# A change to a kernel

A Trainium2 kernel in raw Bass. Each change is traced through the code before it is run; then its result is given, and at the end why.

## The inputs

From the reference program:

~~~python
kernel_name = 'mk_gnn_preln_d4_gnn_r32_7e534f'
~~~

The reference program's inputs, by name, type and shape:

~~~text
x: float32 [3125, 128]
src: int32 [50000]
dst: int32 [50000]
edge_attr_32: float32 [50000, 32]
edge_attr_64: float32 [50000, 64]
edge_type_5: int32 [50000]
node_type_3: int32 [3125]
L0_gnn_We: float32 [3, 64, 128]
L0_gnn_be: float32 [3, 128]
L0_gnn_W1: float32 [3, 128, 128]
L0_gnn_b1: float32 [3, 128]
L0_gnn_W2: float32 [3, 128, 128]
L0_gnn_b2: float32 [3, 128]
L0_gnn_gamma: float32 [3, 128]
L0_gnn_beta: float32 [3, 128]
L1_gnn_WQ: float32 [5, 128, 128]
L1_gnn_WK: float32 [5, 128, 128]
L1_gnn_WV: float32 [5, 128, 128]
L1_gnn_a_vec: float32 [256]
L2_gnn_W_Q: float32 [3, 8, 16, 16]
L2_gnn_W_K: float32 [3, 8, 16, 16]
L2_gnn_W_V: float32 [3, 8, 16, 16]
L2_gnn_W_edge: float32 [5, 8, 16, 16]
L2_gnn_mu: float32 [8, 5]
L2_gnn_W_out: float32 [128, 128]
L2_gnn_b_out: float32 [128]
L2_gnn_ln1_g: float32 [128]
L2_gnn_ln1_b: float32 [128]
L2_gnn_W1: float32 [128, 512]
L2_gnn_b1: float32 [512]
L2_gnn_W2: float32 [512, 128]
L2_gnn_b2: float32 [128]
L2_gnn_ln2_g: float32 [128]
L2_gnn_ln2_b: float32 [128]
L3_gnn_W1: float32 [128, 288]
L3_gnn_b1: float32 [128]
L3_gnn_W2: float32 [128, 128]
L3_gnn_b2: float32 [128]
L3_gnn_Wu: float32 [128, 128]
L3_gnn_bu: float32 [128]
L3_gnn_gamma: float32 [128]
L3_gnn_beta: float32 [128]
~~~

## The kernel

This version passes the check below. Parts that the changes do not touch are left out, as marked.

~~~python
from contextlib import ExitStack
import numpy as np
import concourse.bass as bass
from concourse import mybir
F32 = mybir.dt.float32
I32 = mybir.dt.int32
BF16 = mybir.dt.bfloat16
U8 = mybir.dt.uint8
ALU = mybir.AluOpType
ACT = mybir.ActivationFunctionType
DVE, PE = mybir.EngineType.DVE, mybir.EngineType.PE
AX = mybir.AxisListType.X
P = 128
N, E, D = 3125, 50000, 128
NBLK = (N + P - 1) // P
NPAD = NBLK * P
LASTROWS = N - (NBLK - 1) * P
EA, EB = 64, 32
NREL, NTYPE, NHEAD = 5, 3, 8
HD = D // NHEAD
# ... lines 21 to 23 left out
NT = -(-((E + NBLK * (P - 1)) // P) // (2 * B)) * 2 * B
# ... lines 25 to 32 left out
G = 400
NG = NPAD // G
# ... lines 35 to 37 left out
T1W = D + 4
EAB = EA + EB
# ... lines 40 to 46 stand in the diff
BIG = 1e30
def build(nc, a, out):
    ctx = ExitStack()
    with ctx:
        def sb(name, shape, dt=F32):
            return ctx.enter_context(nc.sbuf_tensor(name, shape, dt))
        def sem(name):
            return ctx.enter_context(nc.semaphore(name))
# ... lines 55 to 63 left out
        tab2 = dram("table_keys_values", [NPAD * NREL, 2 * D])
        tab3 = dram("table_msg", [NPAD, D])
        ident = sb("ident", [P, P])
# ... lines 67 to 74 left out
        score = sb("score", [P, NT * NHEAD])
        X = sb("X", [P, NBLK, D])
        HA = sb("HA", [P, NBLK * (D + W2N)])
        H, AG = HA[:, 0:NPAD].rearrange("p (b d) -> p b d", b=NBLK), HA[:, NPAD:NBLK * (D + W2N)]
        MX = sb("MX", [P, NBLK, NHEAD])
# ... lines 80 to 83 left out
        TY = sb("TY", [P, NT, NREL], BF16)
# ... lines 85 to 95 left out
        small = sb("small", [P, 4, 64])
        small2 = sb("small2", [P, 4, 64])
        small3 = sb("small3", [P, 4, 64])
        small4 = sb("small4", [P, 4, 64])
        gm = sb("gm", [P, 4, B, 10])
        rz = sb("rz", [B * NHEAD, 4, P])
        sf = sb("sf", [B * NHEAD, 2, P])
        stat = sb("stat", [P, 4, 32])
        lnst = sb("lnst", [P, NBLK, 6])
        pcol = sb("pcol", [P, 2])
        wt = sb("wt", [P, 1300])
        bc = sb("bc", [P, 4, D])
        col = sb("col", [P, 16])
        b2row = sb("b2row", [1, D])
        ps = ctx.enter_context(nc.psum_tensor("ps", [P, 8, 512], F32))
        aren = arena[:, :]
        T = [aren[:, i * NPAD:(i + 1) * NPAD] for i in range(5)]
        slotr = sb("slotr", [P, 2, SC], I32)
        joined = sem("joined")
        dve_ch = sem("dve_chain")
        pn_full, pn_free = sem("node_psum_full"), sem("node_psum_free")
        ln_var, ln_std = sem("variance_ready"), sem("deviation_ready")
# ... lines 118 to 149 stand in the diff
        class Join:
            def __init__(self, eng):
                self.eng, self.n = eng, 0
            def to(self, stage):
                upto = STAGES.index(stage) + 1
                assert upto > self.n, stage
                while self.n < upto:
                    self.n += 1
                    self.eng.drain()
                    self.eng.sem_inc(joined, 1)
                    self.eng.wait_ge(joined, 5 * self.n)
        class Chain:
            def __init__(self, eng, s):
                self.eng, self.s, self.n, self.base = eng, s, 0, 0
            def __call__(self, ins):
                self.n += 1
                ins.then_inc(self.s, 1)
                self.eng.wait_ge(self.s, self.base + self.n)
# ... lines 168 to 204 left out
        def run(eng, stages, of=0, head=0):
# ... lines 206 to 278 left out
        XL = AG[:, 0:NPAD].rearrange("p (b d) -> p b d", b=NBLK)
        Qn = XL
# ... lines 281 to 304 left out
        drow = ear[:, :, :].rearrange("p a c -> p (a c)").bitcast(BF16).rearrange("p (s c) -> p s c", s=4)
        junk = msg[:, 0:2].rearrange("p h j w -> p h j w")[:, :, :, 0:NCODE]
# ... lines 307 to 319 stand in the diff
        oN, nrow = (ohT[:, h].rearrange("p b d -> p (b d)").bitcast(BF16).rearrange("p (u c) -> p u c", u=2) for h in range(2))
        NP = [T[3 + i // 2][:, i % 2 * (NPAD // 2):(i % 2 + 1) * (NPAD // 2)].bitcast(BF16).rearrange("p (b d) -> p b d", b=NBLK) for i in range(3)]
# ... lines 322 to 328 stand in the diff
        densum = psf[:, NPAD:NPAD + NBLK * NHEAD].rearrange("p (b g) -> p b g", b=NBLK)
        in_w = {}
# ... lines 331 to 333 left out
        hid_at, out_at, back_at, xt_at = ([GRP + l * (2 * NG + 2 * GRP) + o for l in range(3)] for o in (0, NG, 2 * NG, 2 * NG + GRP))
        hid_done, scaled_act, xt_done = ([GRP + l * (NG + NA + GRP) + o for l in range(3)] for o in (0, NG, NG + NA))
        FULL0, FREE0 = xt_at[2] + GRP, xt_done[2]
        cent_at = [l * (2 * NBLK - NA) for l in range(3)]
# ... lines 338 to 343 stand in the diff
            return slice(z * 512, min(NPAD, z * 512 + 512)), min(512, NPAD - z * 512)
        HID_BANK, OUT_BANK = (7, 0, 1, 2), (3, 4, 5, 6)
        def blocks_scaled(eng, n, l):
            eng.wait_ge(pn_free, scaled_act[l] + min(n, NA))
            if n > NA:
                eng.wait_ge(cent, scaled_dve[l] + n - NA)
        def per_block(v):
            return v.unsqueeze(2).to_broadcast([P, NBLK, D])
# ... lines 352 to 355 left out
        def _(sp):
            join = Join(sp)
            w = [0]
            def load(dst, src, **how):
                w[0] += 16
                sp.dma_start(dst, src, **how).then_inc(w_in, 16)
            def landed():
                sp.wait_ge(w_in, w[0])
# ... lines 364 to 454 left out
            for b in range(NBLK):
                sp.wait_ge(rows_rdy, b + 1)
# ... lines 457 to 459 left out
            for k in range(NB):
                sp.wait_ge(qa.gath[k % 4], 16 * B * (k // 4 + 1))
                if k >= 4:
                    sp.wait_ge(rel_out[k % 4], 16 * (k // 4))
                sp.dma_start(vals[k], vdeep[:, k % DEEP].rearrange("p j d -> p (j d)")).then_inc(rel_out[k % 4], 16)
            sp.wait_ge(dve_made, gm_set)
            for h in range(NHEAD):
                s = slice(h * HD, (h + 1) * HD)
# ... lines 468 to 492 stand in the diff
            join.to("tr_values")
# ... lines 494 to 621 left out
        def _(dve):
# ... lines 623 to 626 left out
            def tt(o, x, y, op):
                return V.tensor_tensor(o, x, y, op)
            def norm(src, dst, relu=False, gb=False):
                for _ in norm_parts(src, dst, relu, gb):
                    pass
# ... lines 632 to 835 left out
            def feature_sums():
                dve.wait_ge(bn_done, NBLK * (norms[0] + 1))
                m0, v0, m1, v1 = (lnst[:, :, c] for c in (1, 2, 4, 5))
                mean, var, gap = (stat[:, q, 0:NBLK] for q in (0, 1, 2))
                ch(tt(mean, m0, m1, ALU.add))
                ch(tt(gap, m0, m1, ALU.subtract))
                ch(tt(var, v0, v1, ALU.add))
                ch(tt(gap, gap, gap, ALU.mult))
                ch(V.scalar_tensor_tensor(var, gap, D / 4, var, ALU.mult, ALU.add))
                ch(V.tensor_scalar(var, var, 1.0 / D, LN_EPS, ALU.mult, ALU.add))
                norms[0] += 1
                dve.sem_inc(ln_var, 1)
                ch(V.tensor_scalar(mean, mean, 0.5, None, ALU.mult))
            def inverse_deviation():
                dve.wait_ge(ln_std, norms[0])
                ch(V.reciprocal(stat[:, 3, 0:NBLK], stat[:, 2, 0:NBLK]))
                dve.sem_inc(rstd_set, 1)
# ... lines 853 to 889 left out
            def rel_features():
# ... lines 891 to 902 left out
                for z in range(GRP):
                    at, n = turned_group(z)
# ... lines 905 to 919 left out
            def split(parts, src, rest):
                ch(V.tensor_copy(parts[0], src))
                ch(tt(rest, src, parts[0], ALU.subtract))
                ch(V.tensor_copy(parts[1], rest))
                ch(tt(parts[2], rest, parts[1], ALU.subtract))
# ... lines 925 to 956 left out
            dve.sem_inc(dve_made, 1)
            ch(V.memset(FR[:, 0:1], 0.0))
            dve.wait_ge(pe_made, sc_turned)
# ... lines 960 to 965 left out
            dve.sem_inc(dve_made, 1)
            dve.wait_ge(act_made, seg_exp)
# ... lines 968 to 971 left out
            dve.sem_inc(dve_made, 1)
# ... lines 973 to 978 stand in the diff
            dve.wait_ge(pe_made, seg_back)
            split([FDP[:, i] for i in range(3)], ps[:, 1:3, 0:NT], FDR)
            for i in range(3):
                for w in range(2):
                    ch(tt(GM[:, :, i, w * NREL:(w + 1) * NREL], TY[:, :, :], FDP[:, i, w, :].unsqueeze(2).to_broadcast([P, NT, NREL]), ALU.mult))
            dve.sem_inc(dve_made, 1)
            def segment_onehots(t):
                if t.late(4):
                    dve.wait_ge(qs2["sums"], t.n - 3)
                tt(ohb[:, t.s4], iota_b[:, :].unsqueeze(1).to_broadcast([P, B, P]),
                   dlb[:, bass.ds(t.k * B, B)].unsqueeze(2).to_broadcast([P, B, P]), ALU.is_equal).then_inc(qs2["onehot"], 1)
# ... lines 990 to 1011 left out
            for b0 in range(0, NBLK, 5):
                _, at = nc.values_load_multi_w_load_instructions(
# ... lines 1014 to 1033 left out
            def pair_logits(t):
# ... lines 1035 to 1037 left out
                got = ps[:, 7, 0:2 * B * 6 * NREL].rearrange("p (j c r) -> p j c r", j=2 * B, c=6)
# ... lines 1039 to 1043 left out
                dve.sem_inc(qa["picked"], 1)
# ... lines 1045 to 1051 left out
                dve.sem_inc(qa["logits"], 1)
# ... lines 1053 to 1056 left out
            def pair_weights(t):
                dve.wait_ge(qa["exp"], t.i + 1)
                if t.late(4):
                    dve.wait_ge(qa["onehot"], t.n - 3)
# ... lines 1061 to 1076 stand in the diff
                dve.wait_ge(resets_in[t.s4], t.u * 16 + 16)
                if t.late(2):
                    dve.wait_ge(qm["back"], t.n - 1)
                V.tensor_tensor_scan(sf[:, t.h, :], rz[:, t.s4, :], ps[0:B * NHEAD, 4 + t.h, 0:P], 0.0, ALU.add, ALU.max).then_inc(qm["scanned"], 1)
            def end_onehots(t):
                if t.late(4):
                    dve.wait_ge(qm["sums"], t.n - 3)
                tt(oh[:, t.s4], iota_n[:, :].unsqueeze(1).to_broadcast([P, B, P]),
                   dl_end[:, bass.ds(t.k * B, B)].unsqueeze(2).to_broadcast([P, B, P]), ALU.is_equal).then_inc(qm["onehot"], 1)
            def max_dst_onehots(t):
# ... lines 1087 to 1090 left out
                V.tensor_scalar(oT[:, t.h, 0], drow[:, t.s4], iota_p, None, ALU.is_equal).then_inc(qm["onehotT"], 1)
            def acc_max(n):
                def body(t):
# ... lines 1094 to 1096 left out
                    got = ps[:, 6 + t.h, 0:B * w].rearrange("p (j c) -> p j c", j=B)
# ... lines 1098 to 1105 left out
                    yield from accumulate(qm, t, into(MX, n), lambda j: cand[:, j, :], ALU.max)
                return body
            def acc_pair(q, agg, w):
                def body(t):
# ... lines 1110 to 1142 stand in the diff
                ch_tr.start(t.k)
                s = small3[:, t.s4, 0:B * NHEAD]
# ... lines 1145 to 1154 left out
                dve.sem_inc(qm["scores"], 1)
# ... lines 1156 to 1225 left out
            dve.sem_inc(dve_made, 1)
            def mp_dst_onehots(t):
# ... lines 1228 to 1231 left out
                V.tensor_scalar(oN[:, t.h], nrow[:, t.h], iota_p, None, ALU.is_equal).then_inc(qp["onehotT"], 1)
            def mp_add(t):
                dve.wait_ge(qp.gath[t.s4], t.u * (16 * B) + 16 * B)
                dve.wait_ge(qp["node"], t.n + 1)
                if t.late(2):
                    dve.wait_ge(qp["relu"], t.n - 1)
# ... lines 1238 to 1246 left out
        def _(act):
            join = Join(act)
            A = nc.scalar
# ... lines 1250 to 1256 stand in the diff
            def turned(dst):
# ... lines 1258 to 1268 stand in the diff
                A.activation(stat[:, 2, 0:NBLK], stat[:, 1, 0:NBLK], ACT.Sqrt).then_inc(ln_std, 1)
            act.wait_ge(cnt_rdy, NBLK + 2)
            for b in range(NBLK):
                A.activation(cum[:, b, :], cum[:, b, :], ACT.Identity, bias=off[0:EP, b:b + 1]).then_inc(moved_by, 1)
            join.to("slots")
            root()
            def relu(q):
                def body(t):
# ... lines 1277 to 1279 left out
                    A.activation(msg[:, t.s4, :, 0:D], mraw[:, t.h], ACT.Relu).then_inc(q["relu"], 1)
                return body
            def attrs_out(t):
# ... lines 1283 to 1285 left out
                A.activation(eato[:, t.h, :], ps[0:EAB, 4, :], ACT.Copy).then_inc(qs["attr_sb"], 1)
                act.wait_ge(qs["attr_sb"], t.n + 1)
                act.dma_start(eat[bass.ds(t.k, 1), :, :].rearrange("a p c -> p (a c)"), eato[:, t.h, :]).then_inc(rout[t.h], 16)
            def copy_rows():
                act.wait_ge(pe_made, rows_turned)
                for w in range(2):
                    A.activation(row16[:, w].rearrange("p g s -> p (g s)"), ps[0:GT, 4 + w, :], ACT.Copy).then_inc(act_made, 1)
                A.activation(keyR, ps[0:GT, 6, :], ACT.Copy).then_inc(act_made, 1)
                act.wait_ge(pe_made, ends_turned)
                A.activation(ENDE, ps[:, 7, 0:NT], ACT.Copy).then_inc(act_made, 1)
            for l in range(3):
                if l == 1:
                    copy_rows()
                if l == 0:
# ... lines 1300 to 1303 left out
                    for z in range(GRP):
                        at, n = turned_group(z)
# ... lines 1306 to 1320 left out
                for z in range(GRP):
                    at, n = turned_group(z)
# ... lines 1323 to 1351 left out
            A.activation(XR, XR, ACT.Exp).then_inc(act_made, 1)
            act.wait_ge(dve_made, comb_in)
            A.activation(NM[:, 0:NREL, :], NM[:, 0:NREL, :], ACT.Exp)
            A.activation(NM[:, 2 * NREL:3 * NREL, :], NM[:, 2 * NREL:3 * NREL, :], ACT.Exp).then_inc(act_made, 1)
            def att_in(t):
                if t.late(4):
                    act.wait_ge(qa["onehotT"], t.n - 3)
                act.dma_start(drow[:, t.s4], slotrow[1:2, bass.ds(t.k * B, B), :].rearrange("w t s -> w (t s)")
                              .to_broadcast([P, B * P])).then_inc(drin[t.s4], 16)
            def att_exp(t):
# ... lines 1362 to 1364 left out
                A.activation(small4[:, t.s4, 2 * B:4 * B], small4[:, t.s4, 0:2 * B], ACT.Exp).then_inc(qa["exp"], 1)
            def weighted_onehots(t):
# ... lines 1367 to 1369 left out
                for j in range(B):
                    ins = A.activation(oh[:, t.s4, j, :], oh[:, t.s4, j, :], ACT.Copy, scale=w[:, j:j + 1])
                ins.then_inc(qa["onehot"], 1)
            def rel_values_back(t):
                act.wait_ge(rel_out[t.s4], t.u * 16 + 16)
                if t.late(4):
# ... lines 1376 to 1384 stand in the diff
                    act.wait_ge(q["turned"], n + 1)
                    if t.has(2):
# ... lines 1387 to 1408 stand in the diff
                if t.late(4):
                    act.wait_ge(qm["sums"], t.n - 3)
                A.activation(gm[:, t.s4, :, 0:NHEAD], ps[:, t.h, 0:B * NHEAD].rearrange("p (j g) -> p j g", j=B), ACT.Copy).then_inc(qm["picked"], 1)
            def max_rows_in(t):
                if t.late(4):
                    act.wait_ge(qm["onehotT"], t.n - 3)
                act.dma_start(drow[:, t.s4], slotrow[1:2, bass.ds(t.k * B, B), :].rearrange("w t s -> w (t s)")
                              .to_broadcast([P, B * P])).then_inc(drin[t.s4], 16)
            run(act, [(7, picked), (0, max_rows_in)])
            join.to("tr_zero")
            def tr_exp(t):
# ... lines 1420 to 1422 left out
                A.activation(msg[:, t.s4, :, D:W2N], small3[:, t.s4, 0:B * NHEAD].rearrange("p (j g) -> p j g", j=B), ACT.Exp).then_inc(qt["exp"], 1)
            def tr_rows_in(t):
                if t.late(4):
                    act.wait_ge(qt["onehotT"], t.n - 3)
                act.dma_start(drow[:, t.s4], slotrow[1:2, bass.ds(t.k * B, B), :].rearrange("w t s -> w (t s)")
                              .to_broadcast([P, B * P])).then_inc(drin[t.s4], 16)
# ... lines 1429 to 1455 left out
            def mp_rows_in(t):
                if t.late(2):
                    act.wait_ge(qp["onehotT"], t.n - 1)
                act.dma_start(nrow[:, t.h], slotrow[1:2, bass.ds(t.k * B, B), :].rearrange("w t s -> w (t s)")
                              .to_broadcast([P, B * P])).then_inc(drin[t.s4], 16)
            run(act, [(0, mp_rows_in), (4, relu(qp))])
            join.to("mp")
# ... lines 1463 to 1472 stand in the diff
            product(T[1], ACT.Relu, col[:, 0:1])
            join.to("mp_updT")
            turned(T[2])
# ... lines 1476 to 1479 left out
        def _(pe):
            join = Join(pe)
            M = nc.tensor
# ... lines 1483 to 1489 stand in the diff
                for g in range((NBLK + 3) // 4):
                    s = group()
                    for j in range(min(4, NBLK - 4 * g)):
                        o = ps[:, s, j * P:(j + 1) * P] if cols is None else ps[0:1, s, j * P:(j + 1) * P]
                        ins = M.transpose(o, src(4 * g + j), ident[:, :])
                    ins.then_inc(pn_full, 1)
            def turn_all(t):
                turn(lambda b: t[:, b, :])
            def product(*terms):
                for g in range(NG):
                    s = group()
                    for n, (w, x) in enumerate(terms):
                        ins = M.matmul(ps[:, s, 0:G], w, x[:, g * G:(g + 1) * G], start=(n == 0), stop=(n == len(terms) - 1))
                    ins.then_inc(pn_full, 1)
# ... lines 1504 to 1651 left out
            def value_products(t):
# ... lines 1653 to 1657 left out
                if b >= 2:
                    pe.wait_ge(rows_rdy, b - 1)
                M.matmul(ps[:, s, :], hb, wt[:, RELW:RELW + 512], start=True, stop=True)
                M.matmul(ps[:, s + 1, 0:D], hb, wt[:, RELW + 512:RELW + NREL * D], start=True, stop=True).then_inc(vt_ps, 1)
            run(pe, [(2, lookups), (0, value_products)], head=HEADK)
            pe.wait_ge(dve_made, sc_set)
            for g in range(NG4):
                ins = M.transpose(ps[0:GT, 0, g * P:(g + 1) * P], S_[:, g * GT:(g + 1) * GT], ident[:, :])
            ins.then_inc(pe_made, 1)
            pe.wait_ge(dve_made, seg_set)
# ... lines 1668 to 1670 left out
            ins.then_inc(pe_made, 1)
            pe.wait_ge(dve_made, gm_set)
            def segment_sums(t):
# ... lines 1674 to 1678 left out
                    ins = M.matmul(ps[:, 3 + t.h, o:o + 9 * NREL], ohb[:, t.s4, j, :],
                                   GM[:, bass.ds(t.k * B + j, 1), :, :].rearrange("p a i c -> p (a i c)"), start=True, stop=True)
# ... lines 1681 to 1690 stand in the diff
                    M.matmul(ps[:, 6, 512 - w:512], iota_b[:, :], KP[:, :, :].rearrange("p i c -> p (i c)")[:, 0:w], start=False, stop=False)
            def att_lookups(t):
# ... lines 1693 to 1708 left out
                ins.then_inc(qa["sums"], 1)
                keep_busy(6, 368)
# ... lines 1711 to 1720 stand in the diff
                    if t.has(2):
                        pe.wait_ge(q["onehotT"], count(t) - 1)
                    for j in range(B):
                        ins = M.transpose(ps[:, t.h, j * P:(j + 1) * P], buf[:, t.s4 % buf.shape[1], j, :], ident[:, :])
                    ins.then_inc(q["turned"], 1)
                return body
            def turn_scores(t):
# ... lines 1728 to 1730 left out
                M.transpose(ps[0:B * NHEAD, 4 + t.h, 0:P], small3[:, t.s4, 0:B * NHEAD], ident[:, :]).then_inc(qm["rows"], 1)
            def turn_maxima(t):
# ... lines 1733 to 1735 left out
                pe.sem_inc(pe_go, 1)
                M.transpose(ps[:, t.h, 0:B * NHEAD], sf[:, t.h, :], ident[0:B * NHEAD, 0:B * NHEAD]).then_inc(qm["back"], 1)
# ... lines 1738 to 1755 left out
            def node_rows(q, rhs, out_of, count, free):
                def body(t):
                    pe.wait_ge(q["onehotT"], count(t) + 1)
                    if t.has(2):
                        pe.wait_ge(q[free], t.n - 1)
# ... lines 1761 to 1765 left out
            def rows_at(v, w):
                return lambda b: v[:, bass.ds(b, 1), 0:w].rearrange("p a w -> p (a w)")
# ... lines 1768 to 1798 stand in the diff
                    pe.wait_ge(qt["picked"], t.n)
                blocks = blocks_of(pe, PE, t)
                for j in range(B):
                    ins = M.matmul(ps[:, 7, j * 3 * NHEAD:(j + 1) * 3 * NHEAD], oT[:, t.h, 0, j * P:(j + 1) * P],
                                   MXP[:, bass.ds(blocks[j], 1), :, :].rearrange("p a i g -> p (a i g)"), start=True, stop=True)
                ins.then_inc(qt["node"], 1)
            def tr_into(t):
                pe.wait_ge(qt["onehot"], t.n + 1)
                pe.wait_ge(qt["messages"], t.n + 1)
                pe.sem_inc(pe_go, 1)
                blocks = blocks_of(pe, PE, t)
                for j in range(B):
                    M.matmul(psf[:, bass.ds(blocks[j] * D, D)], oh[:, t.s4, j, :], msg[:, t.s4, j, 0:D], start=False, stop=False)
                    ins = M.matmul(psf[:, bass.ds(blocks[j] * NHEAD + NPAD, NHEAD)], oh[:, t.s4, j, :], msg[:, t.s4, j, D:W2N],
                                   start=False, stop=False)
                ins.then_inc(qt["sums"], 1)
                keep_busy(9, 176)
# ... lines 1816 to 1823 stand in the diff
            join.to("tr_meanT")
            product((wt[:, 0:D], T[1]))
            join.to("tr_mixT")
# ... lines 1827 to 1840 left out
            for g in range((NBLK + 3) // 4):
# ... lines 1842 to 1845 left out
                ins.then_inc(pn_full, 1)
# ... lines 1847 to 1900 left out
~~~

## The check

Each version is built for the chip and then run in the instruction-level simulator with its race detector on. The run must end, and the outputs must be finite and agree with the reference within bounds. A version can fail by a data race, a semaphore race, a deadlock, NaN or inf, wrong values, a read of memory that it has not written, or a refusal by the build. The simulator fills memory that was never written with NaN and refuses most reads of bytes that still belong to an earlier tile.

## Change 1, to the kernel above

~~~diff
--- before.py
+++ after.py
@@ -40,7 +40,6 @@
 W2N = D + NHEAD
 LN_EPS = 1e-5
 GRP = (NBLK + 3) // 4
-QV_EVACS = 3 * GRP + NG
 NA = 18
 CHUNKS = ((0, 9), (9, 18), (18, NBLK))
 RELW, RELV = 1300 - NREL * D, 1300 - NREL * D - 2 * NREL
@@ -118,32 +117,30 @@
         w_in = sem("weights_in")
         t_out = sem("table_out")
         pool_go, pe_go = (sem(f"{e}_waits_passed") for e in ("pool", "pe"))
-        rows_rdy, vals_rdy = sem("rel_rows_ready"), sem("key_rows_ready")
+        rows_rdy = sem("rel_rows_ready")
         rows_out = [sem(f"rel_rows_out{h}") for h in range(2)]
         keys_out = [sem(f"key_rows_out{h}") for h in range(2)]
         rows_ch = sem("records_chain")
         rank_sem, trs_sem = sem("places_chain"), sem("tr_score_chain")
         bn_done = sem("feature_statistics")
-        outs_set, cent, rstd_set = sem("layer_out_set"), sem("rows_centred"), sem("inverse_deviation_set")
+        outs_set, cent, rstd_set = sem("layer_out_set"), sem("node_rows_set"), sem("inverse_deviation_set")
         resets_in = [sem(f"reset_rows_in{h}") for h in range(4)]
         dve_made, pe_made, act_made = sem("dve_made"), sem("pe_made"), sem("act_made")
-        (x_padded, h_ready, slot_fields, ends_set, ends_taken, relv_set, kq_set, sc_set, seg_in, seg_set, gm_set, comb_in, mr_set, elu_in, node_parts) = range(1, 16)
+        (x_padded, h_ready, slot_fields, ends_set, ends_taken, relv_set, kq_set, sc_set, seg_in, seg_set, gm_set, comb_in, mr_set, node_parts) = range(1, 15)
         (rows_turned, ends_turned, relv_ps, kq_ps, sc_turned, seg_back, rel_sums, tr_sums) = range(1, 9)
-        (dst_rows, src_rows, key_rows, ends_copied, seg_exp, comb_exp, elu_exp) = range(1, 8)
+        (dst_rows, src_rows, key_rows, ends_copied, seg_exp, comb_exp) = range(1, 7)
         rowsd_out = sem("slot_rows_out")
         rel_in = [sem(f"rel_values_in{h}") for h in range(4)]
         rel_out = [sem(f"rel_values_out{h}") for h in range(4)]
         drin = [sem(f"dst_rows_in{h}") for h in range(4)]
         srin = [sem(f"lookup_rows_in{h}") for h in range(4)]
-        kw_ps = sem("key_rows_in_psum")
         values_in = [sem(f"slot_values_in{h}") for h in range(4)]
         values_out = [sem(f"slot_values_out{h}") for h in range(4)]
         weight_set, vt_ps = sem("att_weight_set"), sem("value_rows_in_psum")
         nt_ps, nt_free = sem("node_terms_in_psum"), sem("node_terms_taken")
         STAGES = (["slots", "records"]
-                  + ["rel_vectors", "rel_out"]
-                  + ["tr_clear", "tr_weights", "tr_masked", "tr_T", "tr_keysT", "tr_qv", "tr_keys", "tr_values",
-                     "trA", "tr_zero", "trB", "tr_mean", "tr_meanT", "tr_mixT", "tr_mix", "tr_norm1", "tr_norm1T",
+                  + ["rel_vectors", "tr_values"]
+                  + ["tr_zero", "trB", "tr_mean", "tr_meanT", "tr_mixT", "tr_mix", "tr_norm1", "tr_norm1T",
                      "tr_hiddenT", "tr_ffT", "tr_ff", "tr_out"]
                   + ["mp_weights", "mp_T", "mp_node", "mp_table", "mp", "mp_sumT", "mp_msgT", "mp_updT", "mp_upd",
                      "mp_out"])
@@ -307,13 +304,16 @@
         psf = ps[:, :, :].rearrange("p b c -> p (b c)")
         relsum = psf[:, 0:NPAD].rearrange("p (b d) -> p b d", b=NBLK)
         T3 = [t.rearrange("p (b d) -> p b d", b=NBLK) for t in T]
-        WK_o, WE = 768, score[:, 0:NREL * D]
+        WK_o, WE = 768, score[:, NT:NT + NREL * D]
         WQV = wt[:, 0:NTYPE * 2 * D].rearrange("p (t c) -> p t c", t=NTYPE)
         WKb = wt[:, WK_o:WK_o + NTYPE * D].rearrange("p (t c) -> p t c", t=NTYPE)
         WEb = WE.rearrange("p (t c) -> p t c", t=NREL)
-        ntype_i = small2[:, 1, 0:NBLK].bitcast(I32)
-        ntype_f = small3[:, 1, 0:NBLK]
-        muv = small[:, 0, 0:NHEAD * NREL]
+        muv = small2[:, 2, 0:NHEAD * NREL]
+        TROW, types = T[3], T[4][:, 0:N].bitcast(I32)
+        MXT = aren[:, 0:2 * NTYPE * 512].rearrange("p (s t c) -> p s t c", s=2, t=NTYPE)
+        kTr = aren[:, NPAD:NPAD + 1024].rearrange("p (s c) -> p s c", s=2)
+        zero_b, any_b = b2row[0:1, :].bitcast(BF16)[0:1, 0:P], TY[0:1, 0:104, :].rearrange("p t r -> p (t r)")[0:1, 0:512]
+        Xf = X[:, :, :].rearrange("p b d -> p (b d)")
         flat_ring, flat_msg = (v[:, :, :, :].rearrange("p a b d -> p (a b d)") for v in (ring, msg))
         QB = [v[:, 0:NPAD // 2].bitcast(BF16).rearrange("p (b d) -> p b d", b=NBLK) for v in (flat_ring, flat_msg, AG)]
         q_rest = mraw[:, :, :, :].rearrange("p a b d -> p (a b d)")[:, 0:5 * D].rearrange("p (b d) -> p b d", b=5)
@@ -322,7 +322,7 @@
         n_rest = T3[4][:, NBLK - 4:NBLK, :]
         NED = T[2][0:GT, 0:NG4 * (P + 1)].rearrange("p (g s) -> p g s", g=NG4)
         RSD = T[2][0:GT, 1024:1024 + NG4 * P].rearrange("p (g s) -> p g s", g=NG4)
-        kwb = T[0][:, 0:2 * NREL * D].rearrange("p (h r d) -> p h r d", h=2, r=NREL)
+        kwb = aren[:, NPAD + 1024:NPAD + 1024 + 8 * NREL * D].rearrange("p (s j c) -> p s j c", s=2, j=4)
         kvring = aren[:, NPAD:NPAD + 4 * B * 2 * D].rearrange("p (s j w) -> p s j w", s=4, j=B)
         MXP = T[3][:, 0:NBLK * 3 * NHEAD // 2].bitcast(BF16).rearrange("p (b i g) -> p b i g", b=NBLK, i=3)
         mx_rest = T[3][:, 2 * NPAD // 4:2 * NPAD // 4 + NBLK * NHEAD].rearrange("p (b g) -> p b g", b=NBLK)
@@ -338,6 +338,41 @@
         added_at = cent_at[2] + NBLK
         h_at = cent_at[2] + 2 * NBLK
         scaled_dve = [cent_at[0] + NBLK, cent_at[1] + NBLK, h_at + NBLK]
+        kept_at = scaled_dve[2] + NBLK - NA
+        elu_at = kept_at + GRP
+        hr_at = elu_at + GRP
+        hs_dve, hs_act = hr_at + NBLK, FREE0 + 2 * GRP
+        def group_blocks(z):
+            return range(4 * z, min(NBLK, 4 * z + 4))
+        def group_units(z):
+            return range(2 * z, min(-(-NBLK // 2), 2 * z + 2))
+        def unit_blocks(u):
+            return range(2 * u, min(NBLK, 2 * u + 2))
+        def table_counts():
+            full, free, made = {}, {}, {}
+            f, a, d = FULL0, hs_act + NA, hs_dve + NBLK - NA
+            for i in range(GRP + 2):
+                if i < GRP:
+                    f, d = f + 1, d + NTYPE
+                    full["x", i], made["x", i] = f, d
+                if 0 <= i - 1 < GRP:
+                    f, a = f + 1, a + 1
+                    full["k", i - 1], free["k", i - 1] = f, a
+                    for u in group_units(i - 1):
+                        f, a = f + 1, a + 1
+                        full["qv", u], free["qv", u] = f, a
+                if i >= 2:
+                    for b in group_blocks(i - 2):
+                        f, a = f + 1, a + 1
+                        full["e", b], free["e", b] = f, a
+                    f, d = f + 1, d + 1
+                    full["e4", i - 2], made["e4", i - 2] = f, d
+            return full, free, made, f, a, d
+        full, free, made, FULL1, FREE1, DVE1 = table_counts()
+        def h_scaled(eng, n):
+            eng.wait_ge(pn_free, hs_act + min(n, NA))
+            if n > NA:
+                eng.wait_ge(cent, hs_dve + n - NA)
         def out_block(b):
             return ps[:, b // 4, b % 4 * D:b % 4 * D + D]
         def turned_group(z):
@@ -468,25 +503,25 @@
                 load(WQV[s, :, h * HD:(h + 1) * HD], a["L2_gnn_W_Q"][:, h].rearrange("t d f -> d t f"))
                 load(WQV[s, :, D + h * HD:D + (h + 1) * HD], a["L2_gnn_W_V"][:, h].rearrange("t d f -> d t f"))
                 load(WKb[s, :, s], a["L2_gnn_W_K"][:, h].rearrange("t d f -> d t f"))
-            join.to("tr_clear")
             for h in range(NHEAD):
                 s = slice(h * HD, (h + 1) * HD)
                 load(WEb[s, :, s], a["L2_gnn_W_edge"][:, h].rearrange("t d f -> d t f"))
             load(muv, a["L2_gnn_mu"].rearrange("h r -> (h r)").rearrange("(a c) -> a c", a=1).to_broadcast([P, NHEAD * NREL]))
-            load(ntype_i[:, 0:NBLK - 1], a["node_type_3"][0:(NBLK - 1) * P].rearrange("(b p) -> p b", p=P),
-                 allow_slow_non_contiguous=True)
-            load(ntype_i[0:LASTROWS, NBLK - 1:NBLK], a["node_type_3"][(NBLK - 1) * P:N].rearrange("(p a) -> p a", a=1))
+            sp.wait_ge(dve_made, mr_set)
+            load(types, a["node_type_3"].rearrange("(a n) -> a n", a=1).to_broadcast([P, N]))
+            in_w["tr"] = w[0]
             landed()
-            join.to("tr_keysT")
             t2b = tab2.rearrange("(b p r) (w d) -> b p r w d", p=P, r=NREL, w=2)
-            for b in range(NBLK):
-                sp.wait_ge(pn_free, FREE0 + QV_EVACS + b + 1)
-                sp.dma_start(t2b[b][:, :, 1, :], T3[4][:, b, :].unsqueeze(1).to_broadcast([P, NREL, D])).then_inc(t_out, 16)
-            join.to("tr_qv")
-            t2v = tab2.rearrange("(b p r) (w d) -> b p r w d", p=P, r=NREL, w=2)
-            for b in range(NBLK):
-                sp.wait_ge(vals_rdy, 2 * (b + 1))
-                sp.dma_start(t2v[b][:, :, 0, :], kwb[:, b % 2]).then_inc(keys_out[b % 2], 16)
+            for z in range(GRP + 1):
+                if z < GRP:
+                    for b in group_blocks(z):
+                        sp.wait_ge(pn_free, free["qv", b // 2])
+                        sp.dma_start(t2b[b][:, :, 1, :], T3[4][:, b, :].unsqueeze(1).to_broadcast([P, NREL, D])).then_inc(t_out, 16)
+                if z:
+                    for b in group_blocks(z - 1):
+                        sp.wait_ge(pn_free, free["e", b])
+                        sp.wait_ge(cent, made["e4", z - 1])
+                        sp.dma_start(t2b[b][:, :, 0, :], kwb[:, (z - 1) % 2, b % 4, :].rearrange("p (r d) -> p r d", r=NREL)).then_inc(keys_out[b % 2], 16)
             sp.wait_ge(keys_out[0], 16 * 13)
             sp.wait_ge(keys_out[1], 16 * 12)
             sp.wait_ge(t_out, 16 * (7 + NBLK))
@@ -973,6 +1008,7 @@
             for h in range(2):
                 dve.wait_ge(rows_out[h], 16 * (13 - h))
             ch(V.memset(wt[:, 0:WK_o + NTYPE * D], 0.0))
+            ch(V.memset(WE, 0.0))
             dve.wait_ge(act_made, ends_copied)
             ch(V.memset(GM[:, :, 1:3, 2 * NREL:3 * NREL], 0.0))
             ch(tt(GM[:, :, 0, 2 * NREL:3 * NREL], TY[:, :, :], ENDE.unsqueeze(2).to_broadcast([P, NT, NREL]), ALU.mult))
@@ -1061,16 +1097,57 @@
                 tt(small[:, t.s4, 0:2 * B], small4[:, t.s4, 2 * B:4 * B], small3[:, t.s4, 1:4 * B:2], ALU.mult).then_inc(weight_set, 1)
                 yield
             run(dve, [(6, weights), (5, onehots(qa["plain"], qa["sums"], oh)), (4, logits), (2, dst_onehots)])
+            ch(V.memset(gm[:, :, :, NHEAD:NHEAD + 1], 1.0))
+            ch(V.memset(MX[:, :, :], -BIG))
+            ch(V.memset(TROW[:, N:NPAD], -1.0))
+            dve.wait_ge(w_in, in_w["tr"])
+            ch(V.tensor_copy(TROW[:, 0:N], types))
+            for r in range(NREL):
+                own_r = WEb[:, r, :].rearrange("p (h d) -> p h d", h=NHEAD)
+                ch(V.scalar_tensor_tensor(own_r, own_r, float(HD) ** -0.5,
+                                          muv.rearrange("p (h r) -> p h r", h=NHEAD)[:, :, r:r + 1].to_broadcast([P, NHEAD, HD]), ALU.mult, ALU.mult))
             dve.wait_ge(pe_made, rel_sums)
-            neg = T3[0]
-            ch(V.tensor_scalar(neg, relsum, 0.0, None, ALU.min))
-            dve.sem_inc(dve_made, 1)
-            ch(V.tensor_scalar(T3[1], relsum, 0.0, -1.0, ALU.max, ALU.add))
-            ch(tt(X[:, :, :], X[:, :, :], T3[1], ALU.add))
-            dve.wait_ge(act_made, elu_exp)
-            ch(tt(X[:, :, :], X[:, :, :], neg, ALU.add))
-            norm(X[:, :, :], H[:, :, :], relu=True)
-            join.to("rel_out")
+            for z in range(GRP):
+                at, n = turned_group(z)
+                dve.wait_ge(pn_free, FREE0 + z + 1)
+                V.scalar_tensor_tensor(Xf[:, at], ps[:, z, 0:n], 0.0, Xf[:, at], ALU.max, ALU.add).then_inc(cent, 1)
+            for z in range(GRP + 1):
+                if z < GRP:
+                    at, n = turned_group(z)
+                    dve.wait_ge(pn_free, FREE0 + GRP + z + 1)
+                    dve.wait_ge(cent, kept_at + z + 1)
+                    V.scalar_tensor_tensor(Xf[:, at], T[0][:, at], -1.0, Xf[:, at], ALU.add, ALU.add).then_inc(cent, 1)
+                if z:
+                    dve.wait_ge(cent, elu_at + z)
+                    for b in group_blocks(z - 1):
+                        V.bn_stats(lnst[:, b, :], X[:, b, :]).then_inc(bn_done, 1)
+            feature_sums()
+            for b in range(NBLK):
+                V.tensor_scalar(H[:, b, :], X[:, b, :], stat[:, 0, b:b + 1], 0.0, ALU.subtract, ALU.max).then_inc(cent, 1)
+                if b == 5:
+                    inverse_deviation()
+            for b in range(NA, NBLK):
+                dve.wait_ge(cent, hr_at + b + 1)
+                V.tensor_scalar(H[:, b, :], H[:, b, :], stat[:, 3, b:b + 1], None, ALU.mult).then_inc(cent, 1)
+            for i in range(GRP + 2):
+                if i < GRP:
+                    at, n = turned_group(i)
+                    dve.wait_ge(pn_full, full["x", i])
+                    if i >= 2:
+                        dve.wait_ge(pn_full, full["qv", group_units(i - 2)[-1]])
+                    for t in range(NTYPE):
+                        V.scalar_tensor_tensor(MXT[:, i % 2, t, 0:n], TROW[:, at], float(t), ps[:, i % 2, 0:n], ALU.is_equal, ALU.mult).then_inc(cent, 1)
+                z = i - 2
+                if z >= 0:
+                    b0, nz = 4 * z, len(group_blocks(z))
+                    dve.wait_ge(pn_free, free["qv", group_units(z)[-1]])
+                    split([v[:, b0:b0 + nz, :] for v in QB], Qn[:, b0:b0 + nz, :], q_rest[:, 0:nz, :])
+                    dve.wait_ge(pn_full, full["e4", z])
+                    if z >= 2:
+                        for h in range(2):
+                            dve.wait_ge(keys_out[h], 16 * 2 * (z - 1))
+                    V.tensor_copy(kwb[:, z % 2, 0:nz, 4 * D:], ps[:, 7, 0:nz * D].rearrange("p (j d) -> p j d", j=nz)).then_inc(cent, 1)
+            dve.wait_ge(cent, DVE1)
             ch_acc = Steps(dve, qm["ch_acc"], 2)
             def scan_max(t):
                 dve.wait_ge(qm["rows"], t.n + 1)
@@ -1110,33 +1187,6 @@
                     dve.wait_ge(q["sums"], t.n + 1)
                     yield from accumulate(q, t, into(agg, w), lambda j: ps[:, 4 + 2 * t.h + j // 2, (j % 2) * 256:(j % 2) * 256 + w])
                 return body
-            ch(V.memset(WE, 0.0))
-            ch(V.memset(gm[:, :, :, NHEAD:NHEAD + 1], 1.0))
-            ch(V.memset(ntype_i, 0))
-            ch(V.memset(MX[:, :, :], -BIG))
-            join.to("tr_weights")
-            ch(V.tensor_scalar(muv, muv, float(HD) ** -0.5, None, ALU.mult))
-            ch(V.tensor_copy(ntype_f, ntype_i))
-            for t, o in ((0, T3[3]), (1, T3[4]), (2, XL)):
-                ch(V.tensor_scalar(stat[:, t, 0:NBLK], ntype_f, float(t), None, ALU.is_equal))
-                ch(tt(o, H[:, :, :], per_block(stat[:, t, 0:NBLK]), ALU.mult))
-            join.to("tr_masked")
-            join.to("tr_keysT")
-            for b0 in range(0, NBLK, 5):
-                dve.wait_ge(pn_free, FREE0 + QV_EVACS + b0 + 5)
-                split([v[:, b0:b0 + 5, :] for v in QB], Qn[:, b0:b0 + 5, :], q_rest)
-            join.to("tr_qv")
-            for b in range(NBLK):
-                for part, r0, nr in ((0, 0, 4), (1, 4, 1)):
-                    dve.wait_ge(kw_ps, 2 * b + part + 1)
-                    if b >= 2:
-                        dve.wait_ge(keys_out[b % 2], 16 * (b // 2))
-                    for r in range(r0, r0 + nr):
-                        ins = tt(kwb[:, b % 2, r, :].rearrange("p (h d) -> p h d", h=NHEAD),
-                                 ps[:, 4 + 2 * (b % 2) + part, (r - r0) * D:(r - r0 + 1) * D].rearrange("p (h d) -> p h d", h=NHEAD),
-                                 muv.rearrange("p (h r) -> p h r", h=NHEAD)[:, :, r:r + 1].to_broadcast([P, NHEAD, HD]), ALU.mult)
-                    ins.then_inc(vals_rdy, 1)
-            dve.wait_ge(vals_rdy, 2 * NBLK)
             join.to("tr_values")
             ch_tr = Steps(dve, trs_sem, 3)
             def tr_score(t):
@@ -1250,7 +1300,7 @@
             pn = [0]
             norms = [0]
             def evac(dst, func, bias=0.0, n=1, width=None):
-                act.wait_ge(pn_full, FULL0 + pn[0] + 1)
+                act.wait_ge(pn_full, FULL1 + pn[0] + 1)
                 src = ps[:, 2 * (pn[0] % 2), 0:width]
                 A.activation(dst, src, func, bias=bias).then_inc(pn_free, 1)
                 pn[0] += 1
@@ -1258,11 +1308,11 @@
                 for g in range((NBLK + 3) // 4):
                     n = min(4, NBLK - 4 * g) * P
                     evac(dst[:, g * 512:g * 512 + n], ACT.Copy, width=n)
-                act.wait_ge(pn_free, FREE0 + pn[0])
+                act.wait_ge(pn_free, FREE1 + pn[0])
             def product(dst, func, bias):
                 for g in range(NG):
                     evac(dst[:, g * G:(g + 1) * G], func, bias, width=G)
-                act.wait_ge(pn_free, FREE0 + pn[0])
+                act.wait_ge(pn_free, FREE1 + pn[0])
             def root():
                 norms[0] += 1
                 act.wait_ge(ln_var, norms[0])
@@ -1376,9 +1426,40 @@
                     act.wait_ge(qa["sums"], t.n - 3)
                 act.dma_start(ring[:, t.s4, :, 0:D], vals[bass.ds(t.k, 1)].rearrange("a p (j d) -> p (a j) d", j=B)).then_inc(rel_in[t.s4], 16)
             run(act, [(0, att_in), (7, weighted_onehots), (5, att_exp), (5, rel_values_back)])
-            act.wait_ge(dve_made, elu_in)
-            A.activation(T3[0], T3[0], ACT.Exp).then_inc(act_made, 1)
+            act.wait_ge(pe_made, rel_sums)
+            for z in range(GRP):
+                at, n = turned_group(z)
+                A.activation(T[0][:, at], ps[:, z, 0:n], ACT.Relu, scale=-1.0).then_inc(pn_free, 1)
+            for z in range(GRP):
+                at, n = turned_group(z)
+                act.wait_ge(pn_free, FREE0 + z + 1)
+                A.activation(T[0][:, at], T[0][:, at], ACT.Exp, scale=-1.0).then_inc(pn_free, 1)
             root()
+            act.wait_ge(rstd_set, 5)
+            for b in range(NA):
+                act.wait_ge(cent, hr_at + b + 1)
+                A.activation(H[:, b, :], H[:, b, :], ACT.Copy, scale=stat[:, 3, b:b + 1]).then_inc(pn_free, 1)
+            for i in range(1, GRP + 2):
+                z = i - 1
+                if z < GRP:
+                    at, n = turned_group(z)
+                    act.wait_ge(pn_full, full["k", z])
+                    A.activation(kTr[:, z % 2, 0:n], ps[:, 2, 0:n], ACT.Copy).then_inc(pn_free, 1)
+                    for u in group_units(z):
+                        nu = len(unit_blocks(u))
+                        act.wait_ge(pn_full, full["qv", u])
+                        got = ps[:, 3 + u % 2, 0:nu * 2 * D].rearrange("p (b w d) -> p b w d", b=nu, w=2)
+                        A.activation(Qn[:, 2 * u:2 * u + nu, :], got[:, :, 0, :], ACT.Copy)
+                        A.activation(T3[4][:, 2 * u:2 * u + nu, :], got[:, :, 1, :], ACT.Copy).then_inc(pn_free, 1)
+                z = i - 2
+                if z >= 0:
+                    if z >= 2:
+                        for h in range(2):
+                            act.wait_ge(keys_out[h], 16 * 2 * (z - 1))
+                    for b in group_blocks(z):
+                        act.wait_ge(pn_full, full["e", b])
+                        A.activation(kwb[:, z % 2, b % 4, 0:4 * D], ps[:, 5 + b % 2, :], ACT.Copy).then_inc(pn_free, 1)
+            act.wait_ge(pn_free, FREE1)
             def onehotT(q, count):
                 def body(t):
                     n = count(t)
@@ -1387,22 +1468,6 @@
                         act.wait_ge(q["node"], n - 1)
                     A.activation(ohT[:, t.h], ps[:, t.h, :].rearrange("p (j d) -> p j d", j=B), ACT.Copy).then_inc(q["onehotT"], 1)
                 return body
-            join.to("rel_out")
-            join.to("tr_masked")
-            turned(T[0])
-            turned(T[1])
-            turned(T[2])
-            join.to("tr_T")
-            product(T[3], ACT.Copy, 0.0)
-            join.to("tr_keysT")
-            assert pn[0] == QV_EVACS
-            for b in range(NBLK):
-                act.wait_ge(pn_full, FULL0 + pn[0] + 1)
-                s = 2 * (pn[0] % 2)
-                A.activation(Qn[:, b, :], ps[:, s, 0:D], ACT.Copy)
-                A.activation(T3[4][:, b, :], ps[:, s, D:2 * D], ACT.Copy).then_inc(pn_free, 1)
-                pn[0] += 1
-            act.wait_ge(pn_free, FREE0 + pn[0])
             join.to("tr_values")
             def picked(t):
                 act.wait_ge(qm["back"], t.n + 1)
@@ -1463,10 +1528,10 @@
             turned(T[3])
             for g in range((NBLK + 3) // 4):
                 n = min(4, NBLK - 4 * g) * P
-                act.wait_ge(pn_full, FULL0 + pn[0] + 1)
+                act.wait_ge(pn_full, FULL1 + pn[0] + 1)
                 A.activation(T[4][0:1, g * 512:g * 512 + n], ps[0:1, 2 * (pn[0] % 2), 0:n], ACT.Copy).then_inc(pn_free, 1)
                 pn[0] += 1
-            act.wait_ge(pn_free, FREE0 + pn[0])
+            act.wait_ge(pn_free, FREE1 + pn[0])
             join.to("mp_sumT")
             product(T[0], ACT.Copy, 0.0)
             join.to("mp_msgT")
@@ -1483,7 +1548,7 @@
             pn = [0]
             def group():
                 if pn[0] >= 2:
-                    pe.wait_ge(pn_free, FREE0 + pn[0] - 1)
+                    pe.wait_ge(pn_free, FREE1 + pn[0] - 1)
                 pn[0] += 1
                 return 2 * ((pn[0] - 1) % 2)
             def turn(src, cols=None):
@@ -1681,10 +1746,8 @@
                 ins.then_inc(qs2["sums"], 1)
             run(pe, [(1, segment_sums)])
             pe.wait_ge(qs2["copied"], NB)
-            any_row = X[0:1, 0:4, :].rearrange("p b d -> p (b d)")
             for z in range(7):
-                n = 512
-                M.matmul(ps[:, z, 0:n], b2row[0:1, :], any_row[:, 0:n], start=True, stop=False)
+                M.matmul(ps[:, z, :], zero_b, any_b, start=True, stop=False)
             pe.wait_ge(dve_made, mr_set)
             def keep_busy(n, w):
                 for _ in range(n):
@@ -1711,10 +1774,9 @@
             keep_busy(14, 368)
             run(pe, [(8, att_sums), (3, att_lookups)])
             for z in range(7):
-                n = 512
-                ins = M.matmul(ps[:, z, 0:n], b2row[0:1, :], any_row[:, 0:n], start=False, stop=True)
+                ins = M.matmul(ps[:, z, :], zero_b, any_b, start=False, stop=True)
             ins.then_inc(pe_made, 1)
-            join.to("rel_out")
+            pe.wait_ge(w_in, in_w["tr"])
             def turn_onehot(q, count, made="onehot", buf=oh):
                 def body(t):
                     pe.wait_ge(q[made] if made else onehot_tr, count(t) + 1)
@@ -1768,31 +1830,48 @@
             own = lambda t: t.n
             def pair(w):
                 return lambda t, j: ps[:, 4 + 2 * t.h + j // 2, (j % 2) * 256:(j % 2) * 256 + w]
-            join.to("tr_masked")
-            turn_all(T3[3])
-            turn_all(T3[4])
-            turn_all(XL)
-            join.to("tr_T")
-            product(*[(WKb[:, t, :], T[t]) for t in range(NTYPE)])
-            join.to("tr_keysT")
-            for b in range(NBLK):
-                s = group()
-                for t in range(NTYPE):
-                    ins = M.matmul(ps[:, s, 0:2 * D], T[t][:, b * P:(b + 1) * P], WQV[:, t, :], start=(t == 0), stop=(t == NTYPE - 1))
-                ins.then_inc(pn_full, 1)
-            join.to("tr_qv")
-            for b in range(NBLK):
-                kb, s = T[3][:, b * P:(b + 1) * P], 4 + 2 * (b % 2)
-                if b >= 2:
-                    pe.wait_ge(vals_rdy, 2 * (b - 1))
-                M.matmul(ps[:, s, :], kb, WE[:, 0:512], start=True, stop=True).then_inc(kw_ps, 1)
-                M.matmul(ps[:, s + 1, 0:D], kb, WE[:, 512:NREL * D], start=True, stop=True).then_inc(kw_ps, 1)
+            for i in range(GRP + 2):
+                if i < GRP:
+                    h_scaled(pe, min(NBLK, 4 * i + 4))
+                    if i >= 2:
+                        pe.wait_ge(cent, made["x", i - 2])
+                    for b in group_blocks(i):
+                        ins = M.transpose(ps[:, i % 2, (b % 4) * P:(b % 4) * P + P], H[:, b, :], ident[:, :])
+                    ins.then_inc(pn_full, 1)
+                z = i - 1
+                if 0 <= z < GRP:
+                    at, n = turned_group(z)
+                    pe.wait_ge(cent, made["x", z])
+                    if z:
+                        pe.wait_ge(pn_free, free["k", z - 1])
+                    for t in range(NTYPE):
+                        ins = M.matmul(ps[:, 2, 0:n], WKb[:, t, :], MXT[:, z % 2, t, 0:n], start=(t == 0), stop=(t == NTYPE - 1))
+                    ins.then_inc(pn_full, 1)
+                    for u in group_units(z):
+                        if u >= 2:
+                            pe.wait_ge(pn_free, free["qv", u - 2])
+                        for b in unit_blocks(u):
+                            for t in range(NTYPE):
+                                ins = M.matmul(ps[:, 3 + u % 2, (b % 2) * 2 * D:(b % 2) * 2 * D + 2 * D], MXT[:, z % 2, t, (b % 4) * P:(b % 4) * P + P],
+                                               WQV[:, t, :], start=(t == 0), stop=(t == NTYPE - 1))
+                        ins.then_inc(pn_full, 1)
+                z = i - 2
+                if z >= 0:
+                    pe.wait_ge(pn_free, free["k", z])
+                    for b in group_blocks(z):
+                        if b >= 2:
+                            pe.wait_ge(pn_free, free["e", b - 2])
+                        M.matmul(ps[:, 5 + b % 2, :], kTr[:, z % 2, (b % 4) * P:(b % 4) * P + P], WE[:, 0:512], start=True, stop=True).then_inc(pn_full, 1)
+                    if z:
+                        pe.wait_ge(cent, made["e4", z - 1])
+                    for b in group_blocks(z):
+                        ins = M.matmul(ps[:, 7, (b % 4) * D:(b % 4) * D + D], kTr[:, z % 2, (b % 4) * P:(b % 4) * P + P], WE[:, 512:NREL * D], start=True, stop=True)
+                    ins.then_inc(pn_full, 1)
             join.to("tr_values")
             run(pe, [(8, max_sums), (2, max_lookups), (4, turn_scores), (6, turn_maxima)])
             join.to("tr_zero")
             for z in range(7):
-                n = 512
-                M.matmul(ps[:, z, 0:n], b2row[0:1, :], wt[0:1, 0:n], start=True, stop=False)
+                M.matmul(ps[:, z, :], zero_b, any_b, start=True, stop=False)
             def tr_lookups(t):
                 pe.wait_ge(qt["onehotT"], t.n + 1)
                 if t.late(1):
@@ -1816,8 +1895,7 @@
             keep_busy(28, 176)
             run(pe, [(6, tr_into), (3, tr_lookups)])
             for z in range(7):
-                n = 512
-                ins = M.matmul(ps[:, z, 0:n], b2row[0:1, :], wt[0:1, 0:n], start=False, stop=True)
+                ins = M.matmul(ps[:, z, :], zero_b, any_b, start=False, stop=True)
             ins.then_inc(pe_made, 1)
             join.to("tr_mean")
             turn_all(T3[0])
~~~

### Trace

1. The diff, hunk by hunk.
 - Constants and stages: `QV_EVACS`, `vals_rdy`, `kw_ps`, `elu_in`, `elu_exp` go; the stages from `tr_clear` to `tr_qv`, `rel_out` and `trA` go.
 - Views: `WE` moves to `score[:, NT:NT+640]`, `muv` to `small2[:,2]`; `TROW`=T[3], `types`=T[4], `MXT`, `kTr`, a larger `kwb`, `zero_b`, `any_b` are new.
 - Counting: `kept_at`, `elu_at`, `hr_at`, `hs_dve`, `hs_act` and `table_counts` for `pn_full`, `pn_free`, `cent`.
 - SP: weight loads earlier; table rows leave per group of four blocks on `t_out` and `keys_out[b % 2]`.
 - DVE: early `WE` memset; ELU and norm by group; masked transposes into `MXT`; split; last 128 columns of `kwb`.
 - Old DVE masking block removed. ACT: Relu/Exp, scaling, evacuations; `evac` rebased to `FREE1`/`FULL1`.
 - PE: bf16 zero matmuls; a pipelined table loop over banks 0 to 7.

2. Space and overlap of the arena. NBLK=25, NPAD=3200, GRP=7. `MXT` spans 0..3072, inside T[0]. `kTr` spans 3200..4224. `kwb` spans 4224..4224+5120=9344, below T[3] at 9600. T[0] also holds the ELU scratch: DVE reads `T[0][:, at]` in the kept loop and writes `MXT` later on the same engine, after waits `dve.wait_ge(cent, elu_at + z)` for every group. ACT's Exp writes are covered by `FREE0 + GRP + z + 1`. No overlap remains.

3. Zero matmuls. `b2row` is [1,128] fp32, so its bf16 view has 256 elements and `[0:P]` fits. `TY` is bf16, and 104*5=520 covers 512. Both operands are bf16, one partition; the product is zero as long as `b2row` is zero, which the previous fp32 form needed too, and `TY` is finite since the printed multiplies read it. The initial contents of both stand in left-out lines.

4. Loads into new homes. Does anyone write `WE` out of order? `ch(V.memset(WE, 0.0))` precedes the `sem_inc(dve_made)` that SP meets with `wait_ge(dve_made, gm_set)`. The loads follow, and DVE scales after `dve.wait_ge(w_in, in_w["tr"])`. That target is the full total of loads issued, and `landed()` follows before any later load, so no partial count is met. Whether attention uses `score[:, NT:]` or `small2[:,2]` is in left-out lines; printed weights use `small`, `small3`, `small4`.

5. ELU. ACT computes relu(-x) from bank z, increments `pn_free`; DVE waits `FREE0 + z + 1` before reading bank z, so two engines do not share a bank. exp(-relu(-x)) - 1 plus max(x,0) is ELU. `cent` counts: `kept_at = scaled_dve[2] + 7` is the end of the layer counts, then 7, 7, 25, 7 increments, matching `elu_at`, `hr_at`, `hs_dve`, and the table's start at `hs_dve + 7`. The value 5 in `wait_ge(rstd_set, 5)` depends on left-out norm calls; the removed `norm` followed the same stage.

6. Table counters. `table_counts` orders each trip as x, k, qv units, e blocks, e4. PE issues x, k, qv, e, e4 in that order; ACT frees k, qv, e; DVE makes 3 per x then 1 per e4. Trip 2 by hand: PE transposes group 2 into bank 0 after `made["x", 0]`, does k1, qv2, qv3, then e0 and e1 into banks 5 and 6, and e2 waits `free["e", 0]`. ACT at i=2 takes k1, qv2, qv3, all already issued, then e0. No cycle. Last trip, i=8, z=6: one block, b=24, unit 12; consistent.

7. Ring reuse on chip. Can ACT overwrite `kTr` slot 0 with k2 while e4 of group 0 reads? k2's `pn_full` count comes after e4 of group 0 on PE, and the Trainium skill states that matmuls complete in program order. `MXT` slot 0 is rewritten at i=2 only after `full["qv", 1]`. `QB[2]` shares AG with `Qn`: group z writes floats 256z..256z+256, below or inside Qn blocks already read by the split. Closed.

8. Now `kwb` against its outgoing DMAs. SP: `sp.dma_start(t2b[b][:, :, 0, :], kwb[:, (z - 1) % 2, b % 4, :]...).then_inc(keys_out[b % 2], 16)`. ACT and DVE, before rewriting slot z%2: `wait_ge(keys_out[h], 16 * 2 * (z - 1))`. For z=2 the target is 32, the two DMAs of group 0 on each half (blocks 0 and 2 on `keys_out[0]`). What else may increment it by then?

9. SP issues group 1 (blocks 4 and 6 on `keys_out[0]`) once `free["e", 4..7]` and `made["e4", 1]` hold. Neither depends on group 0's DMAs: ACT and DVE skip the wait for z=0 and z=1, and SP has no `keys_out` wait inside the loop. ACT reaches z=2 at i=4, after k3, qv6 and qv7, so group 1 can be in flight beside group 0. Four DMAs, worth 64, are then outstanding on `keys_out[0]`, and the wait asks for 32.

10. Does the queue order settle it? The Trainium skill's page on DMA says completion is not FIFO per issuing engine, that up to 16 engines post their +1 separately, and that two DMAs in flight on one semaphore let a wait pass early. So 32 may be made of block 0's 16, part of block 2's and some of block 4's. ACT would then overwrite `kwb[:, 0, 2]` while block 2 still leaves.

11. Did the removed form have this? It waited `keys_out[b % 2]` for `16 * (b // 2)` before writing block b, and block b was sent only after that write, so each half had at most one DMA outstanding. The new grouping breaks that one-in-flight property. Middle trip z=4: target 96, groups 0 to 2, while group 3's DMAs may already run; same fault. The final waits 208 and 192 are totals and sound.

12. Forecast. The counters and banks of the table loop appear to close; the exposed point is the `keys_out` wait at z=2, where increments of group 0 and group 1 can both meet the target of 32. A race on the semaphore is the likeliest first report, with the overwrite of `kwb` as its data side.

Verdict before the run: it fails with a semaphore race (chance of passing: 27 in 100).

### Result

The version failed with a semaphore race.

~~~text
SemaphoreRace: Activation (I-20805) waits for semaphore $113 key_rows_out0 >= 32, which can be met by SP (I-958) (incremented it to 16), SP (I-964) (incremented it to 32) and also by SP (I-978) (incremented it to 48), SP (I-984) (incremented it to 64): on hardware the wait may pass after either.
~~~

## Trying a fix

Steps 8 to 11 found it: `key_rows_out0` reaches 32 by I-958 and I-964, group 0's blocks 0 and 2, or through I-978 and I-984, group 1's blocks 4 and 6. The semaphore must follow the slot, `z % 2`; both ACT and DVE carry the same wait.

~~~diff
--- before.py
+++ after.py
@@ -522,5 +522,5 @@
                         sp.wait_ge(pn_free, free["e", b])
                         sp.wait_ge(cent, made["e4", z - 1])
-                        sp.dma_start(t2b[b][:, :, 0, :], kwb[:, (z - 1) % 2, b % 4, :].rearrange("p (r d) -> p r d", r=NREL)).then_inc(keys_out[b % 2], 16)
+                        sp.dma_start(t2b[b][:, :, 0, :], kwb[:, (z - 1) % 2, b % 4, :].rearrange("p (r d) -> p r d", r=NREL)).then_inc(keys_out[(z - 1) % 2], 16)
             sp.wait_ge(keys_out[0], 16 * 13)
             sp.wait_ge(keys_out[1], 16 * 12)
@@ -1145,6 +1145,5 @@
                     dve.wait_ge(pn_full, full["e4", z])
                     if z >= 2:
-                        for h in range(2):
-                            dve.wait_ge(keys_out[h], 16 * 2 * (z - 1))
+                        dve.wait_ge(keys_out[z % 2], 16 * 4 * (z // 2))
                     V.tensor_copy(kwb[:, z % 2, 0:nz, 4 * D:], ps[:, 7, 0:nz * D].rearrange("p (j d) -> p j d", j=nz)).then_inc(cent, 1)
             dve.wait_ge(cent, DVE1)
@@ -1455,6 +1454,5 @@
                 if z >= 0:
                     if z >= 2:
-                        for h in range(2):
-                            act.wait_ge(keys_out[h], 16 * 2 * (z - 1))
+                        act.wait_ge(keys_out[z % 2], 16 * 4 * (z // 2))
                     for b in group_blocks(z):
                         act.wait_ge(pn_full, full["e", b])
~~~

Group z waits for all z // 2 earlier groups of its slot, four DMAs each. SP sends group z on that semaphore only after `free["e", b]` and `made["e4", z]`, which follow both waits, so nothing later can fill the count. Even groups hold 4+4+4+1 = 13 blocks and odd ones 12, so the final waits of 208 and 192 still fit. No cycle appears. The remaining risk is a second fault, in left-out uses of `score` or `small2`, or the count 5. Chance of passing: 77 in 100.

The patched version passed the check.

The run confirms that counting `keys_out` by slot removes the race, in the simulator only, since the patched version was not run on a chip. It cures the fault: a refill now waits for every earlier DMA of its own slot and for none of the other slot's. Groups of four and the two-slot overlap stay; nothing of the change is given up. The ACT and DVE waits were mended together, so neither hunk is proven alone.

## Why change 1 failed

The rule that decides the case comes from the Trainium skill's page on DMA: transfers do not complete in issue order, each engine posts its own +1, and two transfers in flight on one semaphore can satisfy a wait early.

Before the change, the wait for `16 * (b // 2)` ahead of each write kept one DMA outstanding per half.

A chip would likely be harmed: `kwb` could be overwritten while block 2 is still being read, sending wrong table rows (not run).

The trace in hindsight. Steps 8 to 10 decided it and hold. The list in step 1 leaves out the stage `tr_keys`, which also goes. Recounted: `kwb` ends at 4224 + 5120 = 9344, below 9600; the old wait at `z` = 4 asked for 96, six DMAs on each semaphore; 208 and 192 are the totals. Steps 3, 4 and 5 rested partly on left-out lines: the initial contents of `b2row` and `TY`, other users of `score` and `small2`, and the value 5 in `wait_ge(rstd_set, 5)`. The patched version leaves those lines unchanged, so its pass settles them for the simulator. Its `z` = 4 wait becomes 128 on slot 0's semaphore, the eight DMAs of groups 0 and 2.

To carry over. When a buffer ring is regrouped into slots holding several DMA blocks, check each wait on a completion semaphore for increments that it does not count. Each of these must be ordered after the wait, or after the increments that the wait counts. One semaphore per slot is one way to get this, when a slot's next DMAs leave only after the wait for its earlier ones.
